# A change to a kernel

A Trainium2 kernel in raw Bass. Each change is traced through the code before it is run; then its result is given, and at the end why.

## The inputs

From the reference program:

~~~python
kernel_name = 'mk_gnn_ffn_d2_gnn_r16_ba2c1b'
~~~

The reference program's inputs, by name, type and shape:

~~~text
x: float32 [3125, 512]
src: int32 [50000]
dst: int32 [50000]
L0_gnn_Ws: float32 [8, 512, 64]
L0_gnn_Wb: float32 [8, 64]
L0_gnn_a_w: float32 [8, 128]
L0_gnn_a_b: float32 [8]
L0_ffn_Wr: float32 [512, 8]
L0_ffn_W1: float32 [8, 512, 128]
L0_ffn_b1: float32 [8, 128]
L0_ffn_W2: float32 [8, 128, 512]
L0_ffn_b2: float32 [8, 512]
L1_gnn_W_l: float32 [512, 512]
L1_gnn_W_r: float32 [512, 512]
L1_gnn_b: float32 [512]
L1_ffn_gate_w: float32 [64, 512]
L1_ffn_w1: float32 [64, 512, 256]
L1_ffn_w3: float32 [64, 512, 256]
L1_ffn_w2: float32 [64, 256, 512]
L1_ffn_sw1: float32 [512, 512]
L1_ffn_sw3: float32 [512, 512]
L1_ffn_sw2: float32 [512, 512]
~~~

## The kernel

This version passes the check below. Parts that the changes do not touch are left out, as marked.

~~~python
from contextlib import ExitStack
import numpy as np
import concourse.bass as bass
from concourse import mybir
ALU = mybir.AluOpType
ACT = mybir.ActivationFunctionType
AX = mybir.AxisListType
F32 = mybir.dt.float32
BF16 = mybir.dt.bfloat16
I32 = mybir.dt.int32
U32 = mybir.dt.uint32
ds = bass.ds
P = 128
N = 3125
D = 512
KT = D // P
NT = -(-N // P)
# ... lines 18 to 20 left out
H0 = 8
HD = D // H0
SUP = 2
NSUP = -(-E // (P * SUP))
NET = NSUP * SUP
ESLOT = NET * P
NX = NT - 1
NIT = NSUP + NX
HC = HD + 1
RW = H0 * HC + 2
NI2 = NIT // 2
# ... lines 32 to 34 left out
E0, F0, CAP0 = 8, 128, 256
# ... lines 36 to 40 left out
def pairs(eng, count, body):
    for u in range(2):
        body(u, 0, u)
    with eng.Fori(1, count // 2) as k:
        for u in range(2):
            body(k * 2 + u, k, u)
    if count % 2:
        body(count - 1, count // 2, 0)
def skewed(eng, count, skew, body, unroll=2, total=None):
# ... lines 50 to 66 left out
def wait(eng, sem, value):
    if not isinstance(value, int) or value > 0:
        eng.wait_ge(sem, value)
# ... lines 70 to 86 left out
    def sb(self, name, shape, dt=F32):
        return self.ctx.enter_context(self.nc.sbuf_tensor(f"{self.name}_{name}", shape, dt))
    def ps(self, name, shape, dt=F32):
        return self.ctx.enter_context(self.nc.psum_tensor(f"{self.name}_{name}", shape, dt))
# ... lines 91 to 113 left out
class Norm:
    def __init__(self, p, nc):
# ... lines 116 to 125 left out
        self.ready = p.sem("ln_ready")
# ... lines 127 to 131 left out
        ch, vv = Chain(v, self.stat, n * 2), self.nc.vector
# ... lines 133 to 136 left out
    def finish(self, v, n, u, applied):
        ch, vv = Chain(v, self.inv, n), self.nc.vector
# ... lines 139 to 141 left out
        vv.scalar_tensor_tensor(self.fo[:, u, 1:2], self.mv[:, u, 0:1], -1.0, self.fo[:, u, 0:1],
                                ALU.mult, ALU.mult).then_inc(self.ready, 1)
# ... lines 144 to 146 left out
def build(nc, a, out):
    dram = lambda name, shape, dt=F32: nc.dram_tensor(name, shape, dt, kind="Internal").ap()
    tab0 = dram("tab0", [NP, RW])
    esrc = dram("esrc", [NSUP, SUP * P], I32)
    edst = [dram(f"edst{j}", [NSUP, SUP * P], I32) for j in range(3)]
    reld = dram("reld", [NIT, SUP * P], BF16)
    oht = dram("oht", [P, NIT * SUP * P], BF16)
    pend = dram("pend", [NIT * SUP, 4, P])
    pqd = dram("pqd", [2, NIT * SUP])
    xmid = dram("xmid", [NP, D])
    tab1 = dram("tab1", [NP, D + E0])
    sid = dram("sid", [E0, CAP0], I32)
# ... lines 159 to 162 left out
    with ExitStack() as top:
        sb = lambda name, shape, dt=F32: top.enter_context(nc.sbuf_tensor(name, shape, dt))
        K = Shared()
        K.ident = sb("ident", [P, P])
        K.iota = sb("iota", [P, P])
        K.ones = sb("ones", [P, P])
        K.part = sb("part", [P, 1])
        K.src = sb("src_of_item", [P, NIT * SUP], I32)
        K.rel = sb("rel_of_item", [P, NIT * SUP])
        K.blk = sb("blk_of_item", [1, NIT], I32)
        K.rdeg = sb("rdeg", [P, NT, 1])
        K.a3 = sb("a3", [P, NT, 3, H0], BF16)
# ... lines 175 to 186 left out
        with nc.sbuf_tensor("own", [P, NT, D], F32) as own:
            with nc.sbuf_tensor("acc1", [P, NT, D], F32) as acc:
                phase_aggregate(nc, K, "g1", tab2, acc, a, own)
                phase_sage(nc, K, a, acc, own, xmid, tab3, ys, s13, s2, best, tix)
# ... lines 191 to 197 stand in the diff
    NCH = NIT * SUP // CT
    CW = CT * P
    RB = 3
# ... lines 201 to 207 stand in the diff
        prod = p.sb("prod", [P, 2, 2, H0, HD])
        ab = p.sb("ab", [P, H0])
        wb = p.sb("wb", [P, H0, HC])
        cst = p.sb("cst", [P, H0])
# ... lines 212 to 218 left out
        pad = p.sb("pad", [1, 3, SUP * P], I32)
        srow = p.sb("srow", [1, NSUP])
        b0i = p.sb("b0i", [1, NSUP], I32)
        b0f = p.sb("b0f", [1, NSUP])
        junk = p.sb("junk", [NI2, NSUP])
        ip = p.sb("ip", [NI2, 3, 2])
        cnt = p.sb("cnt", [NI2, 3, 2])
        cnti = p.sb("cnti", [NI2, 2], I32)
        bcol = p.sb("bcol", [NI2, 2])
        nb = p.sb("nb", [NI2, 2])
        dup = p.sb("dup", [NI2, 2, 2])
        di = p.sb("di", [NI2, 2, ND, SUP * P], I32)
        df = p.sb("df", [NI2, 2, ND, SUP * P])
        relf = p.sb("relf", [NI2, 2, SUP * P])
        relb = p.sb("relb", [NI2, 2, SUP * P], BF16)
        pp = p.sb("pp", [NI2, 2, SUP, 4, P])
# ... lines 235 to 240 left out
        psL, psK = psX[0:NI2, 0:NSUP], psX[0:1, 256:256 + NIT]
# ... lines 242 to 275 left out
        def _(g):
# ... lines 277 to 281 left out
            for j in range(3):
                nc.gpsimd.iota(ip[:, j, :], [[NI2, 2]], base=j - 1, channel_multiplier=1,
                               allow_small_or_imprecise_dtypes=True).then_inc(firsts, 1)
            nc.gpsimd.memset(K.ident[:], 0.0).then_inc(idz, 1)
# ... lines 286 to 290 left out
            nc.gpsimd.affine_select(out=K.ident[:], in_=K.ident[:], compare_op=ALU.not_equal, fill=1.0,
# ... lines 292 to 310 left out
            for u in range(2):
                g.wait_ge(ost[u], 16 * len(range(u, NCH, 2)))
        @b.sync
        def _(s):
# ... lines 315 to 319 left out
            s.dma_start(wb[:, :, 0:HD], a["L0_gnn_Wb"].partition_broadcast(P)).then_inc(wl, 16)
# ... lines 321 to 341 left out
        def _(c):
# ... lines 343 to 345 left out
            for t, lo, src in ((edst[0], 1, 0), (edst[2], 0, 1)):
                c.dma_start(rows(flat(t)[lo:lo + WHOLE]), rows(a["dst"][src:src + WHOLE])).then_inc(edge, 16)
                c.dma_start(flat(t)[lo + WHOLE:lo + WHOLE + E - src - WHOLE].unsqueeze(0),
                            a["dst"][src + WHOLE:E].unsqueeze(0)).then_inc(edge, 16)
            c.wait_ge(padr, 3)
            for t, lo, hi, v in ((esrc, E, ESLOT, 0), (edst[1], E, ESLOT, 1), (edst[0], 0, 1, 2), (edst[0], E + 1, ESLOT, 1),
                                 (edst[2], E - 1, ESLOT - 1, 1), (edst[2], ESLOT - 1, ESLOT, 2)):
                c.dma_start(flat(t)[lo:hi].unsqueeze(0), pad[:, v, 0:hi - lo]).then_inc(edge, 16)
# ... lines 354 to 360 left out
            for n in range(NT + 2):
# ... lines 362 to 364 left out
                if 0 <= m < NT:
                    c.wait_ge(ln.ready, m + 1)
# ... lines 367 to 370 left out
                if 0 <= m < NT:
# ... lines 372 to 376 left out
                    nc.scalar.activation(xT[:, m % 2, :], psT[m % 2][:], ACT.Copy).then_inc(copied, 1)
        @b.tensor
        def _(t):
# ... lines 380 to 383 left out
            tens.matmul(psL, K.ones[0:1, 0:NI2], b0f[:], start=True, stop=True).then_inc(levels, 1)
# ... lines 385 to 389 left out
            for n in range(NT + 1):
# ... lines 391 to 406 left out
                if n == EDGE_AT + 2:
                    t.wait_ge(reldone, 1)
                    t.wait_ge(blkread, 1)
                    for q in range(2):
                        for h in range(SUP):
                            cols = slice((q * SUP + h) * NI2, (q * SUP + h + 1) * NI2)
# ... lines 413 to 416 left out
        def _(v):
            vv = nc.vector
            nc.vector.memset(K.ones[:], 1.0).then_inc(consts, 1)
# ... lines 420 to 424 left out
            def scores_of(kt):
                src = (w[:, kt, 0:H0 * HC].rearrange("p (h c) -> p h c", c=HC) if kt < KT else wb[:])[:, :, 0:HD]
                wc(vv.tensor_tensor(prod[:, kt % 2], src.unsqueeze(1).to_broadcast([P, 2, H0, HD]), halves, ALU.mult))
                own = w[:, kt, 0:H0 * HC].rearrange("p (h c) -> p h c", c=HC)[:, :, HD:HC] if kt < KT else wb[:, :, HD:HC]
                dst = w[:, kt, H0 * HC:H0 * HC + H0] if kt < KT else cst[:]
                vv.tensor_reduce(own, prod[:, kt % 2, 0], AX.X, ALU.add)
                return vv.tensor_reduce(dst, prod[:, kt % 2, 1], AX.X, ALU.add)
# ... lines 432 to 437 left out
            vv.scalar_tensor_tensor(b0f[:], b0f[:], float(NT - 1), srow[:], ALU.min, ALU.add).then_inc(spread, 1)
# ... lines 439 to 441 left out
            for j in range(3):
                for q in range(2):
                    ch(vv.tensor_scalar(junk[:], psL, ip[:, j, q:q + 1], 0.0, ALU.is_lt, ALU.add, accum_out=cnt[:, j, q:q + 1]))
            vv.tensor_copy(cnti[:], cnt[:, 1]).then_inc(counted, 1)
            vv.tensor_tensor(bcol[:], ip[:, 1], cnt[:, 1], ALU.subtract).then_inc(counted, 1)
            v.wait_ge(counted, 2)
            vv.tensor_scalar(nb[:], bcol[:], -float(P), None, ALU.mult)
            ch(vv.tensor_tensor(dup[:, 0], cnt[:, 0], cnt[:, 1], ALU.is_equal))
            ch(vv.tensor_tensor(dup[:, 1], cnt[:, 1], cnt[:, 2], ALU.is_equal))
# ... lines 451 to 482 left out
            def items():
                v.wait_ge(itemt, 1)
                for q in range(2):
                    ps_of = lambda t: t[:, q * SUP * NI2:(q + 1) * SUP * NI2].rearrange("p (h i) -> p i h", h=SUP)
                    to = slice(q * SUP * NI2, (q + 1) * SUP * NI2)
                    vv.tensor_copy(K.src[:, to].rearrange("p (i h) -> p i h", h=SUP), ps_of(psX))
                    vv.tensor_copy(K.rel[:, to].rearrange("p (i h) -> p i h", h=SUP), ps_of(psY))
            def onehots(c):
                v.wait_ge(rll[c % 2], 16 * (c // 2) + 16)
                wait(v, ost[c % 2], 16 * (c // 2))
                vv.tensor_scalar(oo[:, c % 2, :], rl[:, c % 2, :], K.part[:], None, ALU.is_equal).then_inc(ohd, 1)
            for n in range(NT + 3):
# ... lines 495 to 504 left out
                    vv.tensor_tensor(row[:, m % RB, 0:H0 * HC].rearrange("p (g c) -> p g c", g=2), psS[m % 2][:, :, 0:HB],
                                     wb[:].rearrange("p (g h) c -> p g (h c)", g=2), ALU.add)
                    vv.tensor_tensor(score[:, m, :], psS[m % 2][:, 1, HB:HB + H0], cst[:], ALU.add).then_inc(kept, 1)
                if n == EDGE_AT:
# ... lines 509 to 527 stand in the diff
    HV = H0 - HA
    HW = RW // 2
    LEAD = max(GI) + 4
    assert GS[-1] == NIT and RING % SUP == 0 and TG * H0 == P
    def tiles(g):
        return GI[g] * SUP
    def runs(g):
        j, out = 0, []
        while j < tiles(g):
            r = (GS[g] * SUP + j) % RING
            k = min(tiles(g) - j, RING - r)
            out.append((r, j, k))
            j += k
        return out
    with Phase(nc, "g0") as p:
        LV = 2 * H0 * TG + 2
        G = p.sb("G", [P, RING, RW])
# ... lines 545 to 552 stand in the diff
        zz = p.sb("zz", [P, P])
        F = p.sb("F", [P, P])
        B = p.sb("B", [P, P])
        cin = p.sb("cin", [P, 2])
        df = p.sb("df", [P, P])
        pT = p.sb("pT", [P, P])
        mn = p.sb("mn", [1, H0])
        dm = p.sb("dm", [1, H0])
        fx = p.sb("fx", [1, H0])
        neg = p.sb("neg", [1, H0])
        ohf = p.sb("ohf", [1, 2, P])
# ... lines 564 to 573 stand in the diff
        rl = p.sem("rl")
        start = p.sem("start")
        zero = p.sem("zero")
        td = p.sem("td")
# ... lines 578 to 584 left out
        cch = p.sem("cch")
# ... lines 586 to 593 left out
        pt = p.sem("pt")
        pc = p.sem("pc")
        ft = p.sem("ft")
        scl = p.sem("scl")
        ready = p.sem("ready")
        scaled = p.sem("scaled")
# ... lines 600 to 606 stand in the diff
        PL = 16 * (H0 + 2)
        @b.sync
        def _(s):
            s.dma_start(pqr[:], pqd.rearrange("d t -> (d t)").unsqueeze(0).rearrange("o (d t) -> o d t", d=2)).then_inc(rl, 16)
            for g in range(NG):
                u, T, t0 = g % 2, tiles(g), GS[g] * SUP
                wait(s, td, g - 1)
# ... lines 614 to 618 left out
                s.dma_start(heads(pq[:, vb(g), fwd(T)])[:, :, 1:T],
                            pqd[0:1, t0:t0 + T - 1].unsqueeze(1).to_broadcast([1, H0, T - 1])).then_inc(pl[u], 16)
                s.dma_start(heads(pq[:, vb(g), bwd(T)])[:, :, 0:T - 1],
                            pqd[1:2, t0 + 1:t0 + T].unsqueeze(1).to_broadcast([1, H0, T - 1])).then_inc(pl[u], 16)
        @b.gpsimd
        def _(q):
            for g in range(NG):
                for j in range(GS[g] * SUP, GS[g + 1] * SUP):
                    wait(q, summed, (j - RING) // SUP + 1)
                    q.indirect_dma_start(G[:, j % RING, :], None, tab0,
                                         bass.IndirectOffsetOnAxis(K.src[:, j:j + 1], 0)).then_inc(gs[g % 3], 16)
        @b.tensor
        def _(t):
            tens = nc.tensor
            def targets(g, i):
                u = g % 2
                if i == GS[g]:
# ... lines 636 to 638 left out
                for h in range(SUP):
                    j = (i - GS[g]) * SUP + h
                    ins = tens.matmul(psD[:, j * 3 * H0:(j + 1) * 3 * H0], ot[:, u, j * P:(j + 1) * P],
                                      K.a3[:, ds(blk, 1), :, :].rearrange("p o c h -> p (o c h)"), start=True, stop=True)
                if i == GS[g + 1] - 1:
                    ins.then_inc(td, 1)
            def turn_scores(g):
                n = H0 * tiles(g)
                t.wait_ge(zd, g + 1)
                wait(t, dd, g)
                wait(t, pc, g)
                tens.transpose(psZ[0:n, :], zz[:, 0:n], K.ident[:]).then_inc(zt, 1)
            def turn_ends(g):
                n = H0 * tiles(g)
                t.wait_ge(fb, g + 1)
                tens.transpose(psC[0:1, 0:n], F[0:n, P - 1:P], K.ident[0:n, 0:n])
                tens.transpose(psC[0:1, P:P + n], B[0:n, 0:1], K.ident[0:n, 0:n]).then_inc(ct, 1)
            def turn_carries(g):
# ... lines 657 to 669 stand in the diff
                    wait(t, scl, g - 1)
                    tens.matmul(psF, K.ones[0:1, :], K.ones[0:1, 0:H0], start=True, stop=False)
                    tens.matmul(psF, ohf[:, g % 2, :], fx[:], start=False, stop=False)
                    tens.matmul(psF, ohf[:, g % 2, :], neg[:], start=False, stop=True).then_inc(ft, 1)
            def item(n):
                u, r = n % 2, n * SUP % RING
                t.wait_ge(ready, n + 1)
                t.wait_ge(scaled, n + 1)
                wait(t, added, n - 1)
                for f in range(2):
                    for h in range(SUP):
                        ins = tens.matmul(psA[u][:, f, 0:HW], oh[:, n % OR, h, :], G[:, r + h, f * HW:(f + 1) * HW],
# ... lines 682 to 684 left out
            for i in range(GS[0], GS[1]):
# ... lines 686 to 690 left out
            for i in range(GS[1], GS[2]):
                targets(1, i)
            for n in range(NIT):
                for g in range(1, NG):
                    if n == GS[g] - 4:
                        turn_scores(g)
                    if n == GS[g] - 3:
                        turn_ends(g)
                    if n == GS[g] - 2:
                        turn_carries(g)
                    if n == GS[g] - 1:
# ... lines 702 to 708 stand in the diff
        @b.scalar
        def _(c):
            sc = nc.scalar
            def weights(g):
                T = tiles(g)
                n = H0 * T
                if g:
                    c.wait_ge(dmd, g)
                    wait(c, ft, g - 1)
                    sc.activation(fx[:], dm[:], ACT.Exp).then_inc(fxd, 1)
                c.wait_ge(dd, g + 1)
                wait(c, pt, g)
                sc.activation(pT[0:n, :], df[0:n, :], ACT.Exp).then_inc(pe, 1)
# ... lines 722 to 728 stand in the diff
                    r = (n * SUP + h) % RING
                    for hd in range(HV, H0):
                        x = G[:, r, hd * HC:hd * HC + HD]
                        ins = sc.activation(x, x, ACT.Copy, scale=G[:, r, hd * HC + HD:(hd + 1) * HC])
                ins.then_inc(scaled, 1)
            weights(0)
            for n in range(NIT):
                for g in range(NG):
                    if g and n == GS[g] - 1:
                        weights(g)
                    if n == GS[g]:
                        c.wait_ge(pc, g + 1)
                scale(n)
        @b.vector
        def _(v):
            vv = nc.vector
            kz, kf, kc, km = Chain(v, zch), Chain(v, fch), Chain(v, cch), Chain(v, mch)
            vv.memset(V[:], -BIG)
            vv.memset(neg[:], -1.0)
            vv.memset(pq[:], -BIG).then_inc(start, 1)
            v.wait_ge(start, 1)
            vv.memset(acc[:].rearrange("p t c -> p (t c)"), 0.0).then_inc(zero, 1)
            def scores(g):
                T = tiles(g)
                n = H0 * T
                v.wait_ge(td, g + 1)
                vv.tensor_reduce(z[:, 0:T, :], psD[:, 0:T * 3 * H0].rearrange("p (t c h) -> p t h c", c=3, h=H0),
                                 AX.X, ALU.add).then_inc(tr, 1)
                v.wait_ge(tr, g + 1)
                v.wait_ge(gs[g % 3], 16 * sum(tiles(j) for j in range(g % 3, g + 1, 3)))
                for r, o, k in runs(g):
                    ins = vv.tensor_tensor(z[:, o:o + k, :], z[:, o:o + k, :],
                                           G[:, r:r + k, 0:H0 * HC].rearrange("p t (h c) -> p t h c", c=HC)[:, :, :, HD],
# ... lines 762 to 766 left out
            def scans(g):
                u, n = g % 2, H0 * tiles(g)
                v.wait_ge(pl[u], PL * (g // 2) + PL)
                v.wait_ge(zt, g + 1)
                kf(vv.tensor_tensor_scan(F[0:n, :], pen[0:n, u, 0, :], psZ[0:n, :], -BIG, ALU.add, ALU.max))
                vv.tensor_tensor_scan(B[0:n, ::-1], pen[0:n, u, 2, ::-1], F[0:n, ::-1], -BIG, ALU.add, ALU.max).then_inc(fb, 1)
            def carries(g):
                T, w_, t0 = tiles(g), vb(g), GS[g] * SUP
                n = H0 * T
                firsts, lasts = (psC[0:1, d * P:d * P + n].rearrange("o (h t) -> o h t", h=H0) for d in (1, 0))
                v.wait_ge(ct, g + 1)
                kc(vv.tensor_copy(V[:, w_, 1:1 + 2 * n].rearrange("o (d h t) -> o d h t", d=2, h=H0)[:, :, :, 0:T - 1],
                                  psC[0:1, 0:2 * (P + 1)].rearrange("o (d x) -> o d x", d=2)[:, :, 0:n]
                                  .rearrange("o d (h t) -> o d h t", h=H0)[:, :, :, 0:T - 1]))
                vv.tensor_tensor_scan(C[:, fwd(T)], pq[:, w_, fwd(T)], V[:, w_, fwd(T)], -BIG, ALU.add, ALU.max)
                vv.tensor_tensor_scan(C[:, bwd(T)][:, ::-1], pq[:, w_, bwd(T)][:, ::-1], V[:, w_, bwd(T)][:, ::-1],
# ... lines 783 to 786 left out
                if g:
                    came = heads(V[:, w_, fwd(T)])[:, :, 0]
# ... lines 789 to 793 left out
                    wait(v, ft, g - 2)
                    vv.tensor_scalar(ohf[:, g % 2, :], K.iota[0:1, :], K.rel[0:1, t0:t0 + 1], None,
                                     ALU.is_equal).then_inc(ohd, 1)
                if g + 1 < NG:
                    kc(vv.scalar_tensor_tensor(heads(V[:, vb(g + 1), fwd(tiles(g + 1))])[:, :, 0], heads(C[:, fwd(T)])[:, :, T - 1],
                                               pqr[:, 0, t0 + T - 1:t0 + T], lasts[:, :, T - 1], ALU.add, ALU.max))
            def merge(g):
                u, n = g % 2, H0 * tiles(g)
                v.wait_ge(ci, g + 1)
                km(vv.tensor_copy(cin[0:n, :], psI[0:n, :]))
# ... lines 804 to 806 left out
                vv.tensor_tensor(df[0:n, :], psZ[0:n, :], B[0:n, :], ALU.subtract).then_inc(dd, 1)
            def prep(n):
                r = n * SUP % RING
                wait(v, summed, n - OR + 1)
                vv.tensor_tensor(oh[:, n % OR], K.iota[:].unsqueeze(1).to_broadcast([P, SUP, P]),
# ... lines 812 to 820 stand in the diff
                if n == 0:
                    v.wait_ge(zero, 1)
# ... lines 823 to 828 stand in the diff
                    v.wait_ge(scl, g)
                v.wait_ge(summed, n + 1)
                a1 = acc[:, ds(blk, 1), :].rearrange("p o (f c) -> p (o f) c", f=2)
                vv.tensor_tensor(a1, a1, psA[u][:, :, 0:HW], ALU.add).then_inc(added, 1)
# ... lines 833 to 836 left out
            for n in range(NIT + 2):
                for g in range(1, NG):
                    if n == GS[g] - 4:
                        scores(g)
                    if n == GS[g] - 3:
                        scans(g)
                    if n == GS[g] - 2:
                        carries(g)
                    if n == GS[g] - 1:
                        merge(g)
                if n < NIT:
# ... lines 848 to 850 left out
            v.wait_ge(added, NIT)
GQ = 10
OB = 5
def phase_aggregate(nc, K, name, table, acc, a, own):
    with Phase(nc, name) as p:
        G = p.sb("G", [P, GQ, SUP, D])
# ... lines 857 to 859 left out
        ready = p.sem("ready")
# ... lines 861 to 868 left out
        psP = [p.ps(f"psP{u}", [P, D]) for u in range(2)]
# ... lines 870 to 881 left out
        def quads(eng, body, cuts=(), between=None):
# ... lines 883 to 887 left out
            for turn, act in tuple(cuts) + ((NIT // GQ - 1, None),):
# ... lines 889 to 896 left out
            for q in range(GQ):
                body(NIT - GQ + q, NIT // GQ - 1, q)
        assert NIT % GQ == 0 and GQ % 2 == 0 and GQ % OB == 0
        @b.gpsimd
        def _(g):
            for n in range(NIT):
                q = n % GQ
                wait(g, summed, n - GQ + 1)
                for h in range(SUP):
                    j = n * SUP + h
                    g.indirect_dma_start(G[:, q, h, :], None, table,
# ... lines 908 to 920 left out
        def _(c):
            def turn(k):
                for i, tile, half, u in owns(k):
                    c.wait_ge(turned, i + 1)
                    wait(c, prod, i - 1)
                    nc.scalar.activation(xrT[:, u, :], psU[u][:], ACT.Copy).then_inc(copied, 1)
# ... lines 927 to 930 left out
        def _(t):
            def item(n, k, q):
                u = q % 2
                t.wait_ge(ready, n + 1)
# ... lines 935 to 958 left out
        def _(v):
# ... lines 960 to 962 left out
            def prep(n, k, q):
# ... lines 964 to 966 left out
                ins.then_inc(ready, 1)
# ... lines 968 to 975 left out
            def step(n, k, q):
# ... lines 977 to 989 left out
            v.wait_ge(added, NIT)
# ... lines 991 to 995 left out
def phase_attend(nc, K, a, acc, xmid, tab1, lg):
    with Phase(nc, "at") as p:
# ... lines 998 to 1020 left out
        def _(s):
            s.dma_start(wr[:], a["L0_ffn_Wr"].rearrange("(kt p) e -> p kt e", p=P)).then_inc(wl, 16)
            def step(n, k, q):
# ... lines 1024 to 1030 left out
            skewed(s, NT, 3, step, XB)
# ... lines 1032 to 1034 left out
        def _(c):
            def step(n, k, q):
# ... lines 1037 to 1041 left out
                if within(m, NT):
                    c.wait_ge(ln.ready, m + 1)
# ... lines 1044 to 1048 left out
                if within(m, NT):
# ... lines 1050 to 1053 left out
                    nc.scalar.activation(xnT[:, u, :], psT[u][:], ACT.Copy).then_inc(copied, 1)
            skewed(c, NT, 2, step, XB)
# ... lines 1056 to 1058 left out
        def _(t):
            t.wait_ge(wl, 16)
            def step(n, k, q):
                u = q % 2
                if within(n, NT):
                    t.wait_ge(normed, n + 1)
                    wait(t, copied, n - 1)
                    for kt in range(KT):
                        ins = nc.tensor.transpose(psT[u][:, kt * P:(kt + 1) * P], xn[:, q, kt * P:(kt + 1) * P], K.ident[:])
# ... lines 1068 to 1076 left out
            skewed(t, NT, 1, step, XB)
        @b.vector
        def _(v):
# ... lines 1080 to 1082 left out
            d(vv.tensor_scalar(den[:], cols[:, :, :, HD], 1e-30, None, ALU.max))
# ... lines 1084 to 1086 left out
            def step(n, k, q):
                u = q % 2
                if within(n, NT):
# ... lines 1090 to 1092 left out
                    vv.tensor_tensor(o.rearrange("p (h d) -> p h d", h=H0),
                                     acc[:, ds(n, 1), 0:H0 * HC].rearrange("p o (h c) -> p (o h) c", c=HC)[:, :, 0:HD],
                                     den[:, ds(n, 1), :].rearrange("p o h -> p (o h)").unsqueeze(2)
                                     .to_broadcast([P, H0, HD]), ALU.mult).then_inc(mean, 1)
# ... lines 1097 to 1106 left out
                    v.wait_ge(prod, m + 1)
                    vv.tensor_scalar(lg[:, ds(m, 1), :].rearrange("p o e -> p (o e)"), psL[um][:, 0:E0], 0.0, None,
                                     ALU.add).then_inc(read, 1)
            skewed(v, NT, 4, step, XB)
# ... lines 1111 to 1116 stand in the diff
        pv = p.sb("pv", [P, 1])
        v_ = p.sb("v", [P, NT, E0])
        m8 = p.sb("m8", [P, E0])
        m1 = p.sb("m1", [E0, 1])
# ... lines 1121 to 1129 stand in the diff
        tot = p.sb("tot", [P, NT, E0])
        inc = p.sb("inc", [P, NT, E0])
        rank = p.sb("rank", [P, NT, E0])
        zero = p.sb("zero", [P, NT])
        tri = p.sb("tri", [P, P])
        ri = p.sb("ri", [P, 3, NT, E0], I32)
# ... lines 1136 to 1141 left out
        idi = p.sb("idi", [S, E0, S], I32)
        ps = [p.ps(f"ps{u}", [P, D]) for u in range(4)]
        psC = [p.ps(f"psC{u}", [P, D]) for u in range(2)]
        g1 = p.sem("g1"); vch = p.sem("vch"); tv = p.sem("tv"); vt = p.sem("vt"); ex = p.sem("ex"); xe = p.sem("xe")
        lc = p.sem("lc"); cs = p.sem("cs"); cd = p.sem("cd"); dd = p.sem("dd"); st = p.sem("st")
        b = p.block(K.counted)
        @b.gpsimd
        def _(g):
            nc.gpsimd.affine_select(out=tri[:], in_=K.ones[:], compare_op=ALU.is_gt, fill=0.0, base=0,
# ... lines 1151 to 1154 left out
        def _(s):
            s.wait_ge(dd, 1)
            s.dma_start(tab1[:, D:D + E0].rearrange("(t p) e -> p t e", p=P), v_[:]).then_inc(st, 16)
# ... lines 1158 to 1161 left out
        def _(c):
            c.wait_ge(ex, 1)
            nc.scalar.activation(v_[:], v_[:], ACT.Exp).then_inc(xe, 1)
        flat = lambda t: t[:].rearrange("p t e -> p (t e)")
        @b.tensor
        def _(t):
            tens = nc.tensor
            t.wait_ge(tv, 1)
            tens.transpose(ps[0][0:E0, 0:P], m8[:], K.ident[:]).then_inc(vt, 1)
            t.wait_ge(tv, 2)
            tens.matmul(ps[1][:, 0:E0], K.ones[0:E0, :], dg[:], start=True, stop=True).then_inc(vt, 1)
            t.wait_ge(tv, 3)
# ... lines 1174 to 1181 stand in the diff
            tens.matmul(ps[1][:, 0:W], tri[:], flat(hit), start=True, stop=True)
            tens.matmul(ps[2][:, 0:W], K.ones[:], flat(hit), start=True, stop=True).then_inc(vt, 1)
            t.wait_ge(tv, 5)
            tens.matmul(ps[1][:, 0:W], tri[:], flat(hit), start=True, stop=True)
            tens.matmul(ps[2][:, 0:W], K.ones[:], flat(hit), start=True, stop=True).then_inc(vt, 1)
# ... lines 1187 to 1194 left out
        def _(v):
            vv = nc.vector
            ch = Chain(v, vch)
            eh = lambda t: t[:].rearrange("p t e -> p e t")
            bc = lambda t: t.unsqueeze(1).to_broadcast([P, NT, E0])
            v.wait_ge(g1, 2)
            ch(vv.tensor_reduce(pv[:], K.ident[:, 0:TAIL], AX.X, ALU.add))
# ... lines 1202 to 1206 left out
            vv.tensor_reduce(m8[:], eh(lg), AX.X, ALU.max).then_inc(tv, 1)
            v.wait_ge(vt, 1)
            ch(vv.tensor_reduce(m1[:], ps[0][0:E0, 0:P], AX.X, ALU.max))
            vv.tensor_scalar(dg[:], K.ident[0:E0, 0:E0], m1[:], None, ALU.mult).then_inc(tv, 1)
            v.wait_ge(vt, 2)
            vv.tensor_tensor(v_[:], lg[:], bc(ps[1][:, 0:E0]), ALU.subtract).then_inc(ex, 1)
            v.wait_ge(xe, 1)
            vv.tensor_reduce(rs[:], eh(v_), AX.X, ALU.add).then_inc(tv, 1)
            v.wait_ge(vt, 3)
            ch(vv.reciprocal(need[:], ps[2][:, 0:E0]))
            vv.tensor_tensor(v_[:], v_[:], bc(need[:]), ALU.mult).then_inc(dd, 1)
            v.wait_ge(st, 16)
# ... lines 1219 to 1235 stand in the diff
            vv.tensor_reduce(m8[:], eh(gt), AX.X, ALU.add).then_inc(tv, 1)
            def ranks():
                ch(vv.tensor_copy(flat(tot), ps[2][:, 0:W]))
                for e in range(E0):
# ... lines 1240 to 1244 left out
            ch(vv.tensor_scalar(need[:], ps[0][:, 0:E0], -1.0, float(CAP0), ALU.mult, ALU.add))
            ranks()
            ch(vv.tensor_tensor(rank[:], rank[:], bc(need[:]), ALU.is_lt))
            ch(vv.tensor_tensor(hit[:], hit[:], rank[:], ALU.mult))
            vv.tensor_tensor(hit[:], hit[:], gt[:], ALU.add).then_inc(tv, 1)
# ... lines 1250 to 1253 left out
            ch(vv.tensor_single_scalar(ri[:, 2], ri[:, 0], S - 1, ALU.bitwise_and))
            ch(vv.tensor_copy(rf[:], ri[:, 1:3]))
            ch(vv.tensor_scalar(gt[:], hit[:], -1000.0, 1000.0, ALU.mult, ALU.add))
            ch(vv.tensor_tensor(rf[:, 0], rf[:, 0], gt[:], ALU.add))
            io = K.iota[:, 0:S].unsqueeze(1).to_broadcast([P, W, S])
            for j, o in ((0, oa), (1, obm)):
                ch(vv.tensor_tensor(o[:], io, rf[:, j].rearrange("p t e -> p (t e)").unsqueeze(2).to_broadcast([P, W, S]),
                                    ALU.is_equal))
            ch(vv.tensor_scalar(ob[:, :, 0, :], obm[:], K.part[:], None, ALU.mult))
            vv.tensor_tensor(ob[:, :, 1, :].rearrange("p (t e) s -> p t e s", e=E0),
                             obm[:].rearrange("p (t e) s -> p t e s", e=E0),
                             tio[:].unsqueeze(2).unsqueeze(3).to_broadcast([P, NT, E0, S]), ALU.mult).then_inc(tv, 1)
            v.wait_ge(vt, 6)
            r = ps[3][0:S, 0:E0 * 2 * S].rearrange("a (e w b) -> a e w b", w=2, b=S)
            ch(vv.tensor_scalar(idf[:], r[:, :, 1, :], float(P), None, ALU.mult))
            ch(vv.tensor_tensor(idf[:], idf[:], r[:, :, 0, :], ALU.add))
            vv.tensor_copy(idi[:], idf[:]).then_inc(dd, 1)
def phase_experts0(nc, K, a, tab1, sid, xmid):
    HC = CAP0 // P
    NJ = E0 * HC
    R = D + E0
    with Phase(nc, "e0") as p:
        ix = p.sb("ix", [P, NJ], I32)
# ... lines 1277 to 1281 left out
        xT = p.sb("xT", [P, 2, KT, CAP0])
        hT = p.sb("hT", [F0, 2, CAP0])
# ... lines 1284 to 1291 left out
        def _(s):
            with nc.allow_non_contiguous_dma(reason="slot tokens to one per partition"):
# ... lines 1294 to 1296 left out
            with nc.allow_non_contiguous_dma(reason="biases to one per partition"):
# ... lines 1298 to 1319 left out
        def _(t):
            tens = nc.tensor
            for e in range(E0):
                u = e % 2
                t.wait_ge(got[e], 16 * HC)
                for c in range(HC):
                    wait(t, cop, 2 * e - 1 + c)
                    for kt in range(KT):
                        ins = tens.transpose(psT[2 * u + c][:, kt * P:(kt + 1) * P],
                                             g[:, e * HC + c, kt * P:(kt + 1) * P], K.ident[:])
# ... lines 1330 to 1343 left out
        def _(c_):
            for e in range(E0):
                u = e % 2
                for c in range(HC):
                    c_.wait_ge(turned, HC * e + c + 1)
                    wait(c_, hd, e - 1)
                    nc.scalar.activation(xT[:, u, :, c * P:(c + 1) * P],
                                         psT[2 * u + c][:].rearrange("p (k t) -> p k t", k=KT), ACT.Copy).then_inc(cop, 1)
# ... lines 1352 to 1355 left out
                nc.scalar.activation(hT[:, u, :], psH[u][:, 0:CAP0], ACT.Gelu, bias=b1[:, e:e + 1]).then_inc(act, 1)
# ... lines 1357 to 1368 left out
def phase_norm2(nc, K, xmid, tab2):
    with Phase(nc, "n2") as p:
# ... lines 1371 to 1385 left out
        def _(c):
            def step(n, k, q):
# ... lines 1388 to 1392 left out
                if within(m, NT):
                    c.wait_ge(ln.ready, m + 1)
# ... lines 1395 to 1405 left out
        def _(v):
            def step(n, k, q):
# ... lines 1408 to 1416 left out
def phase_sage(nc, K, a, acc, own, xmid, tab3, ys, s13, s2, top, tix):
# ... lines 1418 to 1430 left out
    STEPS = n0
    with Phase(nc, "sg") as p:
# ... lines 1433 to 1456 left out
        ready = p.sem("ready")
# ... lines 1458 to 1513 left out
        def _(c):
            c.wait_ge(gt, 1)
            nc.scalar.activation(gT[:], psG[0][:, 0:KT * E1].rearrange("p (k e) -> p k e", k=KT), ACT.Copy).then_inc(gc, 1)
            c.wait_ge(ready, 1)
            for n in range(STEPS + 1):
                u = n % 2
                if n < NT:
                    c.wait_ge(turned, n + 1)
                    wait(c, prod, n - 1)
                    nc.scalar.activation(xT[:, u], psT[u][:].rearrange("p (k t) -> p k t", k=KT),
                                         ACT.Copy).then_inc(cop, 1)
# ... lines 1525 to 1529 left out
                for i in gates.get(n, ()):
                    c.wait_ge(tn, i + 1)
                    nc.scalar.activation(own[:, i, :], psN[i % 2][:], ACT.Copy).then_inc(cn, 1)
# ... lines 1533 to 1585 left out
        def _(v):
            vv = nc.vector
            vv.memset(eps[:], EPS).then_inc(ready, 1)
# ... lines 1589 to 1638 left out
def phase_moe(nc, K, a, xmid, tab3, xsh, ys, xnT, s13, s2, top, tix, out):
# ... lines 1640 to 1648 left out
    with Phase(nc, "mo") as p:
# ... lines 1650 to 1659 left out
        bank = [p.ps(f"bank{u}", [P, D]) for u in range(8)]
# ... lines 1661 to 1734 left out
        up = p.sem("up")
# ... lines 1736 to 1746 left out
        cd = p.sem("cd")
# ... lines 1748 to 1770 left out
        def up_load(s, n, k, q, e):
            wait(s, up, n - NW + 1)
# ... lines 1773 to 1779 left out
        def _(s):
# ... lines 1781 to 1803 left out
            for n in range(NT + XB):
                m = n - XB
                if m >= 0:
                    s.wait_ge(cd, m + 1)
# ... lines 1808 to 1814 left out
        def _(q_):
# ... lines 1816 to 1833 left out
            for n in range(NT):
                wait(q_, cd, n - XB + 1)
# ... lines 1836 to 1838 left out
        def shared_up(t, j, f):
            tiles = groups[j]
# ... lines 1841 to 1848 left out
        def shared_down(t, j):
            t.wait_ge(shd, (j + 1) * KT)
            for i, n in enumerate(groups[j]):
                wait(t, zd, min(n, NSH) - 1)
                wait(t, cd, n - 1 if n > NSH + 1 else 0)
# ... lines 1854 to 1858 left out
        def _(t):
# ... lines 1860 to 1868 left out
            def overs():
                t.wait_ge(oqd, 1)
                tens.matmul(psR[1][0:1, 0:P], oq[:], K.ident[:], start=True, stop=True).then_inc(ovd, 1)
# ... lines 1872 to 1877 left out
            def turn():
                t.wait_ge(idd, 1)
                tens.transpose(psR[1][:, 0:NI1], idf[:], K.ident[0:NI1, 0:NI1]).then_inc(idt, 1)
# ... lines 1881 to 1891 left out
            def step(n, k, q):
                u = q % 2
                m, km, qm = prev(n, k, q, 1)
                if n_ok(n, q, 1):
# ... lines 1896 to 1902 left out
                    ins.then_inc(up, 1)
# ... lines 1904 to 1932 left out
        def _(c_):
# ... lines 1934 to 1941 left out
            def step(n, k, q):
                m, km, qm = prev(n, k, q, 1)
                um = qm % 2
                if n_ok(n, q, 1):
                    c_.wait_ge(up, m + 1)
# ... lines 1947 to 1949 left out
                if n_ok(n, q, 2):
                    c_.wait_ge(ht, m + 1)
                    wait(c_, yd, m - 1)
                    nc.scalar.activation(hT[:, um], eU[um][:, 0:F1].rearrange("p (c t) -> p c t", t=P),
                                         ACT.Copy).then_inc(hc, 1)
                if n_ok(n, q, 0):
                    u = q % 2
                    c_.wait_ge(turned, n + 1)
                    wait(c_, up, n - 1)
                    nc.scalar.activation(xT[:, u], eX[u][:].rearrange("p (k t) -> p k t", k=KT), ACT.Copy).then_inc(cop, 1)
# ... lines 1960 to 1967 left out
            nc.scalar.activation(fin[:], K.part[0:1, :], ACT.Copy).then_inc(allst, 1)
# ... lines 1969 to 1971 left out
        def _(v):
# ... lines 1973 to 2031 left out
            vv.tensor_scalar(oq[:], oq[:], float(E1 - 1), None, ALU.min).then_inc(oqd, 1)
# ... lines 2033 to 2074 left out
            def onehots(r):
                wait(v, om, r)
                vv.tensor_tensor(oa[:], K.iota[:, 0:NI1].unsqueeze(1).to_broadcast([P, PB, NI1]), spread(fi, r, NI1),
                                 ALU.is_equal)
                ch(vv.tensor_tensor(ob[:, :, 0, :], K.iota[:].unsqueeze(1).to_broadcast([P, PB, P]), spread(lo, r, P),
                                    ALU.is_equal))
                vv.tensor_scalar(ob[:, :, 1, :], ob[:, :, 0, :], K.part[:], None, ALU.mult)
                vv.tensor_tensor(ob[:, :, 2, :], ob[:, :, 0, :], spread(ti, r, P), ALU.mult).then_inc(od, 1)
# ... lines 2083 to 2104 left out
            def step(n, k, q):
# ... lines 2106 to 2120 left out
            def combine(n):
# ... lines 2122 to 2137 left out
                ins.then_inc(cd, 1)
# ... lines 2139 to 2166 left out
~~~

## The check

Each version is built for the chip and then run in the instruction-level simulator with its race detector on. The run must end, and the outputs must be finite and agree with the reference within bounds. A version can fail by a data race, a semaphore race, a deadlock, NaN or inf, wrong values, a read of memory that it has not written, or a refusal by the build. The simulator fills memory that was never written with NaN and refuses most reads of bytes that still belong to an earlier tile.

## Change 1, to the kernel above

~~~diff
--- before.py
+++ after.py
@@ -191,7 +191,7 @@
             phase_moe(nc, K, a, xmid, tab3, xsh, ys, own, s13, s2, best, tix, out)
 XB = 4
 EDGE_AT = 3
-OH_AT = 9
+OH_AT = 7
 CT = 44
 def phase_first(nc, K, a, tab0, esrc, edst, reld, oht, pend, pqd):
     ND = 4
@@ -201,7 +201,7 @@
     FX = 6
     HB = H0 // 2 * HC
     WHOLE = (NSUP - 1) * SUP * P
-    assert NCH * CT == NIT * SUP and 2 * NI2 == NIT and NI2 <= P
+    assert NCH * CT == NIT * SUP and OH_AT + 2 * NCH <= NT + 4 and 2 * NI2 == NIT and NI2 <= P
     with Phase(nc, "fi") as p:
         w = p.sb("w", [P, KT, H0 * HC + H0])
         aw = p.sb("aw", [P, H0, 2 * HD])
@@ -509,19 +509,19 @@
                     edges()
                 if n == EDGE_AT + 3:
                     items()
-                if 0 <= n - OH_AT < NCH:
-                    onehots(n - OH_AT)
+                if n >= OH_AT and (n - OH_AT) % 2 == 0 and (n - OH_AT) // 2 < NCH:
+                    onehots((n - OH_AT) // 2)
             v.wait_ge(kept, NT)
             ch(vv.tensor_copy(K.a3[:, :, 0, :], score[:]))
             ch(vv.tensor_tensor(res[:], score[:], K.a3[:, :, 0, :], ALU.subtract))
             ch(vv.tensor_copy(K.a3[:, :, 1, :], res[:]))
             ch(vv.tensor_tensor(res[:], res[:], K.a3[:, :, 1, :], ALU.subtract))
             ch(vv.tensor_copy(K.a3[:, :, 2, :], res[:]))
-GI = (4,) + (8,) * 27
+GI = (4,) + (8,) * 26 + (4, 4)
 GS = tuple(sum(GI[:j]) for j in range(len(GI) + 1))
 RING = 40
 OR = 4
-HA = 3
+HA = 4
 def phase_gat(nc, K, tab0, oht, pend, pqd, acc):
     NG = len(GI)
     TG = max(GI) * SUP
@@ -545,8 +545,8 @@
         oh = p.sb("oh", [P, OR, SUP, P])
         ot = p.sb("ot", [P, 2, TG * P], BF16)
         pen = p.sb("pen", [P, 2, 4, P])
-        pq = p.sb("pq", [1, 3, LV])
-        V = p.sb("V", [1, 3, LV])
+        pq = p.sb("pq", [1, 5, LV])
+        V = p.sb("V", [1, 5, LV])
         C = p.sb("C", [1, LV])
         pqr = p.sb("pqr", [1, 2, NIT * SUP])
         z = p.sb("z", [P, TG, H0])
@@ -564,10 +564,11 @@
         psA = [p.ps(f"psA{u}", [P, 2, D]) for u in range(2)]
         psD = p.ps("psD", [P, D])
         psM = p.ps("psM", [P, D])
-        psC = p.ps("psC", [P, D])
-        psZ, psP = psM[:, 0:P], psM[:, P:2 * P]
-        psE = p.ps("psE", [P, D])
-        psI, psF = psE[:, 0:2], psE[:, 8:8 + H0]
+        psP = [p.ps(f"psP{u}", [P, D]) for u in range(2)]
+        psZ = psM[:, 0:P]
+        psI = psM[:, P:P + 2]
+        psC = psM[:, P + 8:3 * P + 10]
+        psF = psD[:, 3 * P + 8:3 * P + 8 + H0]
         gs = [p.gather_sem(f"gs{j}") for j in range(3)]
         ol = [p.sem(f"ol{u}") for u in range(2)]
         pl = [p.sem(f"pl{u}") for u in range(2)]
@@ -600,7 +601,7 @@
         summed = p.sem("summed")
         added = p.sem("added")
         b = p.block(K.counted)
-        vb = lambda g: 2 if g == 0 else g % 2
+        vb = lambda g: 2 if g == 0 else g % 2 + (3 if GI[g] < max(GI) else 0)
         fwd = lambda T: slice(0, H0 * T)
         bwd = lambda T: slice(H0 * T + 1, 2 * H0 * T + 1)
         heads = lambda t: t.rearrange("o (h j) -> o h j", h=H0)
@@ -657,13 +658,13 @@
                 T = tiles(g)
                 n = H0 * T
                 t.wait_ge(cr, g + 1)
+                t.wait_ge(cch, 2 + 4 * g - (g == NG - 1))
                 tens.transpose(psI[0:n, 0:1], C[:, fwd(T)], K.ident[0:1, 0:1])
                 tens.transpose(psI[0:n, 1:2], C[:, bwd(T)], K.ident[0:1, 0:1]).then_inc(ci, 1)
             def turn_weights(g):
                 n = H0 * tiles(g)
                 t.wait_ge(pe, g + 1)
-                wait(t, pc, g)
-                tens.transpose(psP[:, 0:n], pT[0:n, :], K.ident[0:n, 0:n]).then_inc(pt, 1)
+                tens.transpose(psP[g % 2][:, 0:n], pT[0:n, :], K.ident[0:n, 0:n]).then_inc(pt, 1)
                 if g:
                     t.wait_ge(fxd, g)
                     t.wait_ge(ohd, g)
@@ -702,7 +703,7 @@
                         turn_weights(g)
                 item(n)
                 for g in range(2, NG):
-                    k = n - (GS[g] - LEAD)
+                    k = n - max(GS[g] - LEAD, GS[g - 1] - 4)
                     if 0 <= k < GI[g] // 2:
                         targets(g, GS[g] + 2 * k)
                         targets(g, GS[g] + 2 * k + 1)
@@ -722,7 +723,7 @@
                 c.wait_ge(pt, g + 1)
                 for r, o, k in runs(g):
                     ins = sc.activation(G[:, r:r + k, 0:H0 * HC].rearrange("p t (h c) -> p t h c", c=HC)[:, :, :, HD],
-                                        psP[:, 0:n].rearrange("p (h t) -> p t h", h=H0)[:, o:o + k, :], ACT.Copy)
+                                        psP[g % 2][:, 0:n].rearrange("p (h t) -> p t h", h=H0)[:, o:o + k, :], ACT.Copy)
                 ins.then_inc(pc, 1)
             def scale(n):
                 for h in range(SUP):
@@ -812,9 +813,11 @@
                                  K.rel[:, n * SUP:(n + 1) * SUP].unsqueeze(2).to_broadcast([P, SUP, P]), ALU.is_equal)
                 if n in GS:
                     v.wait_ge(pc, GS.index(n) + 1)
-                x = G[:, r:r + SUP, 0:HV * HC].rearrange("p t (h c) -> p t h c", c=HC)
-                vv.tensor_tensor(x[:, :, :, 0:HD], x[:, :, :, 0:HD], x[:, :, :, HD:HC].to_broadcast([P, SUP, HV, HD]),
-                                 ALU.mult).then_inc(ready, 1)
+                g = next(g for g in range(NG) if GS[g] <= n < GS[g + 1])
+                j = (n - GS[g]) * SUP
+                w = psP[g % 2][:, 0:H0 * tiles(g)].rearrange("p (h t) -> p t h", h=H0)[:, j:j + SUP, 0:HV]
+                x = G[:, r:r + SUP, 0:HV * HC].rearrange("p t (h c) -> p t h c", c=HC)[:, :, :, 0:HD]
+                vv.tensor_tensor(x, x, w.unsqueeze(3).to_broadcast([P, SUP, HV, HD]), ALU.mult).then_inc(ready, 1)
             def add(n):
                 u = n % 2
                 blk = v.value_load(K.blk[0:1, n:n + 1], min_val=0, max_val=NT - 1)
@@ -823,6 +826,8 @@
                 wait(v, added, n)
                 if n and n in GS:
                     g = GS.index(n)
+                    if g + 1 < NG:
+                        v.wait_ge(td, g + 2)
                     x = acc[:, ds(blk, 1), 0:H0 * HC].rearrange("p o (h c) -> p (o h) c", c=HC)
                     v.wait_ge(ft, g)
                     vv.tensor_tensor(x, x, psF.unsqueeze(2).to_broadcast([P, H0, HC]), ALU.mult).then_inc(scl, 1)
@@ -1111,6 +1116,8 @@
             v.wait_ge(read, NT)
 def phase_route0(nc, K, lg, tab1, sid):
     BITS = 30
+    STEPS = BITS // 2
+    NC = 3
     W = NT * E0
     S = 16
     with Phase(nc, "r0") as p:
@@ -1121,9 +1128,13 @@
         dg = p.sb("dg", [E0, E0])
         rs = p.sb("rs", [P, E0])
         thr = p.sb("thr", [P, E0], I32)
-        cand = p.sb("cand", [P, E0], I32)
-        bit = p.sb("bit", [P, 1], I32)
-        msk = p.sb("msk", [P, E0], I32)
+        cand = p.sb("cand", [P, NC, E0], I32)
+        inc_ = p.sb("inc_", [P, NC, E0], I32)
+        bit = p.sb("bit", [P, 1])
+        msk = p.sb("msk", [P, E0, NC])
+        up = p.sb("up", [P, E0], I32)
+        hits = p.sb("hits", [P, NC, NT, E0])
+        cnt = p.sb("cnt", [P, NC, E0])
         hit = p.sb("hit", [P, NT, E0])
         gt = p.sb("gt", [P, NT, E0])
         need = p.sb("need", [P, E0])
@@ -1174,8 +1185,9 @@
             tens.matmul(ps[2][:, 0:E0], K.ones[:], rs[:], start=True, stop=True).then_inc(vt, 1)
             def count(n, k, u):
                 t.wait_ge(cs, n + 1)
-                tens.matmul(psC[u][:, 0:E0], K.ones[:], m8[:], start=True, stop=True).then_inc(cd, 1)
-            pairs(t, BITS, count)
+                tens.matmul(psC[u][:, 0:NC * E0], K.ones[:], cnt[:].rearrange("p c e -> p (c e)"), start=True,
+                            stop=True).then_inc(cd, 1)
+            pairs(t, STEPS, count)
             t.wait_ge(tv, 4)
             t.wait_ge(g1, 2)
             tens.matmul(ps[0][:, 0:E0], K.ones[:], m8[:], start=True, stop=True)
@@ -1219,17 +1231,25 @@
             ch(vv.tensor_scalar(v_[:, NT - 1, :], v_[:, NT - 1, :], pv[:], None, ALU.add))
             ch(vv.tensor_scalar(v_[:, NT - 1, :], v_[:, NT - 1, :], 1.0, None, ALU.subtract))
             ch(vv.memset(thr[:], 0))
-            ch(vv.memset(bit[:], 1 << (BITS - 1)))
+            ch(vv.memset(bit[:], float(1 << (BITS - 2))))
+            for c in range(NC):
+                ins = vv.memset(inc_[:, c, :], (c + 1) << (BITS - 2))
+            ch(ins)
             def step(n, k, u):
                 c = Chain(v, lc, n * 5)
-                c(vv.tensor_tensor(cand[:], thr[:], bit[:].to_broadcast([P, E0]), ALU.bitwise_or))
-                c(vv.tensor_tensor(hit[:], v_[:], bc(cand[:].bitcast(F32)), ALU.is_ge))
-                vv.tensor_reduce(m8[:], eh(hit), AX.X, ALU.add).then_inc(cs, 1)
+                c(vv.tensor_tensor(cand[:], thr[:].unsqueeze(1).to_broadcast([P, NC, E0]), inc_[:], ALU.bitwise_or))
+                c(vv.tensor_tensor(hits[:], v_[:].unsqueeze(1).to_broadcast([P, NC, NT, E0]),
+                                   cand[:].bitcast(F32).unsqueeze(2).to_broadcast([P, NC, NT, E0]), ALU.is_ge))
+                vv.tensor_reduce(cnt[:], hits[:].rearrange("p c t e -> p c e t"), AX.X, ALU.add).then_inc(cs, 1)
+                vv.tensor_single_scalar(inc_[:], inc_[:], 2, ALU.logical_shift_right)
                 v.wait_ge(cd, n + 1)
-                c(vv.tensor_scalar(msk[:], psC[u][:, 0:E0], CAP0 - 0.5, -1.0, ALU.is_gt, ALU.mult))
-                c(vv.scalar_tensor_tensor(thr[:], msk[:], bit[:], thr[:], ALU.bitwise_and, ALU.bitwise_or))
-                c(vv.tensor_single_scalar(bit[:], bit[:], 1, ALU.logical_shift_right))
-            pairs(v, BITS, step)
+                c(vv.tensor_scalar(msk[:], psC[u][:, 0:NC * E0].rearrange("p (c e) -> p e c", c=NC), CAP0 - 0.5, bit[:],
+                                   ALU.is_gt, ALU.mult))
+                vv.tensor_scalar(bit[:], bit[:], 0.25, None, ALU.mult)
+                with nc.allow_low_precision(reason="a whole number of at most two bits, shifted"):
+                    c(vv.tensor_reduce(up[:], msk[:], AX.X, ALU.add))
+                c(vv.tensor_tensor(thr[:], thr[:], up[:], ALU.bitwise_or))
+            pairs(v, STEPS, step)
             tf = bc(thr[:].bitcast(F32))
             ch(vv.tensor_tensor(gt[:], v_[:], tf, ALU.is_gt))
             ch(vv.tensor_tensor(hit[:], v_[:], tf, ALU.is_equal))
~~~

### Trace

1. Hunks, in order.
 - phase_first: OH_AT 9→7, `onehots` every second trip, wider assert.
 - GI becomes 4, 26×8, 4, 4; HA is 4.
 - pq and V grow to five rows.
 - PSUM: psP gets two tensors; psC and psI move into psM; psF moves into psD.
 - `vb` gives short groups rows 3 and 4.
 - turn_carries gains a cch wait; turn_weights loses a pc wait and alternates psP.
 - `targets` starts at a new trip; the scalar copy reads psP[g % 2].
 - `prep` multiplies straight from psP; `add` gains a td wait.
 - route0: two bits per step, with cand, inc_, hits, cnt, up and msk.

2. phase_first. NT is 25 and the groups sum to 4+208+8 = 220 = NIT, so NCH = 440/44 = 10. The assert reads 7+20 = 27 <= 29. The trips are n = 7, 9, ..., 25, all inside range(28), so all ten chunks are issued. `items()` is at n = 6. The lines that load rl are left out, so their order against trip 7 cannot be checked.

3. Group bounds. NG = 29, GS[26] = 204, GS[27] = 212, GS[28] = 216, GS[29] = 220. The assert on GS[-1] holds.

4. PSUM space. psA takes 2×2 banks, then psD, psM, psP0 and psP1 take one each: 8. Within psM, psZ is 0:128, psI 128:130, psC 136:394. Within psD, targets use up to 16*24 = 384 columns and psF is 392:400. No bytes overlap. The psF group of three matmuls is consecutive on the tensor queue, so no other `start=True` clears its bits midway.

5. Is psM ordered between engines? turn_scores(g) waits dd >= g, after merge(g-1) has read psI and psZ. turn_ends(g) waits fb, after both scans. turn_carries(g) waits cr and cch, meant to cover the read of `lasts`. The count 2+4g needs two kc calls at g = 0 and four later; the printed ones are the copy and the final scalar_tensor_tensor, and the rest lie in left-out lines. In the last group the final one is absent, which the subtraction matches. carries(g) itself waits only for ft >= g-2, from an earlier turn_weights, so the new wait closes no visible cycle.

6. psP. Vector `prep` reads psP[g % 2] through group g, after pc >= g+1. turn_weights(g+2) rewrites it after pe >= g+3, whose source is merge(g+2) on vector, at trip GS[g+2]-1. All preps of group g lie earlier in that queue, and the scalar copy precedes them through pc. For g = 26 and 28, merge(28) is at trip 215, while group 26 ended at trip 211. Ordered. One PSUM input and one SBUF input is legal on vector.

7. V and pq rows. Group 27 uses 1+3 = 4, group 28 uses 0+3 = 3, group 0 uses 2. The memset fills all five with -BIG, so the T-dependent gaps hold a defined value. `wait(s, td, g - 1)` for the loads is unchanged in form.

8. Now psD, shared by target scores (tensor writes, vector reads in `scores`) and psF (tensor writes in turn_weights, vector reads in `add`). The Trainium skill's PSUM page says two engines in one bank and quadrant at once collide even at disjoint columns, so each pair needs an order.

9. Middle trip, g = 10: GS[10] = 76. turn_weights(10) is at tensor trip 75, before item(75). targets(11) uses max(84-12, 76-4) = 72, trips 72..75, each after the item. Thus td reaches 12 after the psF matmuls. scores(11), at vector trip 80, waits td >= 12 and is ordered behind the psF write. add(76) waits td >= 12 too, so its psF read does not meet those targets. Closed for groups of eight.

10. First trips: turn_weights(0) writes no psF. turn_weights(1) is at tensor trip 3, and targets(2) ends at trip 3 after item(3); scores(2) waits td >= 3. Closed.

11. Last groups. targets(27): max(200, 200) = 200, trips 200 and 201. targets(28): max(204, 208) = 208, GI//2 = 2, trips 208 and 209. td therefore reaches 29 at tensor trip 209. turn_weights(27) is at trip 211, after that increment. scores(28) is at vector trip 216-4 = 212. Its only wait before the read is `v.wait_ge(td, g + 1)`, i.e. td >= 29, already met at trip 209. Does anything else order the psF write of turn_weights(27) before it?

12. Vector before trip 212's scores: merge(27) at trip 211, then prep(211), which waits `summed` 208, then a lagged add. The loop runs NIT+2 trips, which points to add(n-2), so add(209), waiting item(209); the call is in left-out lines. Even item(210) precedes turn_weights(27). The wait `pc >= 28` comes in prep(212), after scores(28) within the trip. add(212), with `ft >= 27`, is later again.

13. The other direction: turn_weights(27) waits pe >= 28 (released through merge(27)), fxd >= 27, ohd >= 27 and scl >= 26 (add(204)). All come from vector work before scores(28), or from scalar work fed by it. So merge(27) releases the tensor engine towards the three psF matmuls while vector proceeds to `tensor_reduce(z..., psD[:, 0:192]...)`. Nothing orders them. psF spans all 128 partitions, so every quadrant is shared.

14. Check scores(27) against psF of group 26: td reaches 28 at trip 201, before turn_weights(26) at 203. But scores(27) is at vector trip 208, after add(204), which waits ft >= 26. Closed there; the gap is only for group 28, where a four-item group puts scores before the previous scaling.

15. route0. First candidates are 1, 2, 3 << 28; fifteen steps cover thirty bits. The chain counts cand, hits, msk, up, thr = 5, matching n*5. inc_ shifts after cand is complete, and bit is scaled after msk is complete. The sum of passing candidates times bit is 0 to 3 bits' worth, exact in fp32 and as int32, under the low-precision permission. cnt is written before cs. Three counts of eight fill 24 psC columns. Sound.

16. Weighing. The hole in steps 11–13 holds on every schedule as a missing order: tensor writes psD columns 392:400 for group 27 while vector reads psD for group 28's scores. It is a bank conflict of disjoint columns. Hidden chain counts and phase_first loads remain minor unknowns. The forecast is that the race detector reports psD.

Verdict before the run: it fails with a data race (chance of passing: 10 in 100).

### Result

The version failed with a data race.

~~~text
PsumBankConflict: PSUM bank conflict (core 0): DVE READ(g0_psD) and the earlier PE WRITE(g0_psD) both use PSUM bank 4, partitions 0-31, and nothing orders them: the earlier instruction is PE instruction #1844 and engine DVE is only synchronized with PE instructions through #1836.
Prior Instruction I-9345 :  PE Matmult out=[dt.float32@g0_psD_set+392:[[512, 128], [1, 8]]] in=[dt.float32@g0_neg_set:[[8, 1], [1, 8]], dt.float32@g0_ohf_set+128:[[256, 1], [1, 128]]] start_tensor_calc=False stop_tensor_calc=True tile_size=(32, 128) tile_position=(0, 0)  update:S[g0_ft]++1
Current Instruction I-17059 : DVE TensorReduce wait:S[g0_td]>=29 out=[dt.float32@g0_z_set:[[128, 128], [1, 64]]] in=[dt.float32@g0_psD_set:[[512, 128], [24, 8], [1, 8], [8, 3]]] op=AluOpType.add axis=AxisListType.X  update:S[g0_tr]++1
~~~

## Trying a fix

Steps 11 to 13 found this. PE instruction #1844 is the third psF matmul of turn_weights(27), at columns 392:400; the DVE TensorReduce waiting td>=29 is scores(28), synchronized only through #1836. It needs ft >= 27 before its psD read.

~~~diff
--- before.py
+++ after.py
@@ -753,4 +753,5 @@
                 T = tiles(g)
                 n = H0 * T
+                wait(v, ft, g - 1)
                 v.wait_ge(td, g + 1)
                 vv.tensor_reduce(z[:, 0:T, :], psD[:, 0:T * 3 * H0].rearrange("p (t c h) -> p t h c", c=3, h=H0),
~~~

The reduce of scores(28) now follows all three psF matmuls of group 27. The wait should not deadlock: turn_weights(27) is at tensor trip 211 and depends on merge(27) and add(204), both earlier than vector trip 212. For groups of eight the count was reached trips before. What remains is the cch count, which rests partly on left-out lines, and any fault in route0 that the stop hid. Chance of passing: 83 in 100.

The patched version passed the check.

The run confirms that ft >= 27 before the psD reduce of scores(28) closes the conflict, and that neither the route0 hunk nor the cch count fails the check; the patched version was not run on a chip. The patch cures the fault. It gives up the overlap of that reduce with turn_weights(27), and of the change it undoes nothing. No hunk was tested alone.

## Why change 1 failed

The deciding rule comes from the Trainium skill's PSUM page: two engines in one bank and quadrant at once collide even at disjoint columns, so if the accesses overlap in time a chip raises a collision error, and the reduce may read wrong data. Before the change `psF` lay in `psE`, a tensor apart from psD, so the reduce shared no bank with it. With groups of eight, td also covered the previous group's psF matmuls.

The trace in hindsight. Steps 11 to 13 decided it, and they hold. Step 5 is false where it says that carries(g) "itself waits only for ft >= g-2": `v.wait_ge(ct, g + 1)` is printed too. Its kc count rested on left-out lines, as did add(n-2) in step 12; step 2 left the rl loads open. The patched version's pass, which keeps those parts, shows no fault there in the simulator.

To carry over. When a PSUM tile moves into a bank that another engine reads or writes, find what orders each pair of accesses by two engines to the same bank and quadrant, in whichever direction they run, and recompute the trips for every irregular group size. Here two short groups put the `td` increment before the psF matmuls.
